# A change to a kernel

A Trainium2 kernel in raw Bass. Each change is traced through the code before it is run; then its result is given, and at the end why.

## The inputs

From the reference program:

~~~python
kernel_name = 'mk_metaformer_d4_conv_nhwc256_r4_ac9c43'
~~~

The reference program's inputs, by name, type and shape:

~~~text
x: float32 [8, 32, 32, 64]
L0_ffn_Wr: float32 [64, 8]
L0_ffn_br: float32 [8]
L0_ffn_ln_g: float32 [8, 64]
L0_ffn_ln_b: float32 [8, 64]
L0_ffn_W1: float32 [8, 64, 256]
L0_ffn_b1: float32 [8, 256]
L0_ffn_W2: float32 [8, 256, 64]
L0_ffn_b2: float32 [8, 64]
L1_conv_w1: float32 [1, 1, 64, 16]
L1_conv_b1: float32 [1, 1, 1, 16]
L1_conv_w2: float32 [3, 3, 64, 16]
L1_conv_b2: float32 [1, 1, 1, 16]
L1_conv_w3: float32 [1, 1, 64, 1]
L1_conv_b3: float32 [1, 1, 1, 1]
L1_ffn_Wr: float32 [64, 8]
L1_ffn_br: float32 [8]
L1_ffn_ln_g: float32 [8, 64]
L1_ffn_ln_b: float32 [8, 64]
L1_ffn_W1: float32 [8, 64, 256]
L1_ffn_b1: float32 [8, 256]
L1_ffn_W2: float32 [8, 256, 64]
L1_ffn_b2: float32 [8, 64]
L2_conv_z1: float32 [64, 16]
L2_conv_z2: float32 [144, 16]
L2_conv_z3: float32 [16, 64]
L2_conv_bn1_bias: float32 [16]
L2_conv_bn1_weight: float32 []
L2_conv_bn2_bias: float32 [16]
L2_conv_bn2_weight: float32 []
L2_conv_bn3_bias: float32 [64]
L2_conv_bn3_weight: float32 []
L2_ffn_router_w: float32 [8, 64]
L2_ffn_w1: float32 [8, 682, 64]
L2_ffn_w2: float32 [8, 64, 682]
L2_ffn_w3: float32 [8, 682, 64]
L3_conv_weights: float32 [32, 32, 32, 32, 2]
L3_conv_pct: float32 [32, 33, 32]
L3_conv_w: float32 [32]
L3_ffn_router_w: float32 [8, 64]
L3_ffn_w1: float32 [8, 682, 64]
L3_ffn_w2: float32 [8, 64, 682]
L3_ffn_w3: float32 [8, 682, 64]
~~~

## The kernel

This version passes the check below. Parts that the changes do not touch are left out, as marked.

~~~python
import math
from contextlib import ExitStack
import numpy as np
import concourse.bass as bass
from concourse import mybir
F32 = mybir.dt.float32
F32R = mybir.dt.float32r
I32 = mybir.dt.int32
ALU = mybir.AluOpType
ACT = mybir.ActivationFunctionType
AX = mybir.AxisListType
P = 128
BATCH, SIDE, CH = 8, 32, 64
B4, B2 = 4, 2
TILES = B2 * SIDE
GROUP = 4
GROUPS = TILES // GROUP
NTOK = GROUP * P
# ... lines 19 to 40 left out
def norm_vector(nc, dve, k, ch, squared, rooted, twice=False, into=None):
# ... lines 42 to 53 left out
    scale = k.rstd
    if twice:
# ... lines 56 to 60 left out
        scale = k.mean
# ... lines 62 to 81 left out
class TurnSems:
    def __init__(self, sem):
        self.split_hi, self.split, self.turned, self.kept = (
            sem(n) for n in ("split_hi", "split", "turned", "kept"))
# ... lines 86 to 94 left out
def turn_vector(nc, dve, k, s, columns, beside_pair=None):
    def take(g, slot):
        dve.wait_ge(s.multiplied, g + 1)
        product = k.small_ps[slot][:, 0:GROUP * 2 * columns].rearrange("p (t a n) -> p t n a", a=2, n=columns)
        nc.vector.tensor_reduce(k.R[:, bass.ds(g * GROUP, GROUP), :], product, AX.X, ALU.add).then_inc(s.taken, 1)
    def split(g, slot, first):
        tiles = k.normed[:, bass.ds(g * GROUP, GROUP), :]
        if not first:
            dve.wait_ge(s.turned, g - 1)
# ... lines 104 to 131 left out
def turn_tensor(nc, pe, k, s, keep, columns):
    def turn(g, slot, first):
# ... lines 134 to 142 left out
        last.then_inc(s.turned, 1)
    def product(g, slot, first):
# ... lines 145 to 162 left out
def turn_scalar(nc, act, k, s, keep, columns, before_pair=None):
    def step(g, slot, first):
        act.wait_ge(s.turned, g + 1)
        if keep:
            nc.scalar.copy(k.T[:, bass.ds(g * NTOK, NTOK)], k.turn_ps[slot][:, :]).then_inc(s.kept, 1)
        if columns:
            if not first:
                act.wait_ge(s.multiplied, g - 1)
            nc.scalar.copy(k.ring[:, slot, :], k.turn_ps[slot][:, :]).then_inc(s.ringed, 1)
# ... lines 172 to 186 left out
def norm_turn_vector(nc, dve, k, ch, s, columns, squared, rooted, twice=False):
# ... lines 188 to 197 left out
    def scale(q, beside=None):
# ... lines 199 to 230 left out
    scale(0, beside=2)
# ... lines 232 to 259 left out
class PlainSems:
    def __init__(self, sem):
        self.turned, self.kept, self.multiplied, self.small_loaded = (
            sem(n) for n in ("turned", "kept", "multiplied", "small_loaded"))
def plain_norm_vector(nc, dve, k, ch, squared, rooted, twice):
# ... lines 265 to 273 left out
    def scale(q, beside=None):
# ... lines 275 to 295 left out
    scale(0, beside=2)
    variance(1)
    scale(1, beside=3)
# ... lines 299 to 302 left out
def plain_turn_tensor(nc, pe, k, vec, s, columns, beside=None):
    def turn(g):
# ... lines 305 to 312 left out
        last.then_inc(s.turned, 1)
    def product(g):
# ... lines 315 to 330 left out
def plain_norm_turn_scalar(nc, act, k, vec, s, squared, rooted, eps, twice):
# ... lines 332 to 343 left out
    def keep(q):
        for g in range(q * SUPERS // QUARTERS, (q + 1) * SUPERS // QUARTERS):
            act.wait_ge(s.turned, g + 1)
            nc.scalar.copy(k.T[:, g * NTOK:(g + 1) * NTOK], k.turn_ps[g % 2][:, :]).then_inc(s.kept, 1)
# ... lines 348 to 362 left out
def logits_vector(nc, ch, k, twice):
    for half in (0, 1):
        product = k.small_ps[half][:, 0:TILES // 2 * E].rearrange("p (t e) -> p t e", e=E)
        L = k.R[:, half:TILES:2, :]
        if twice:
            scale = k.root2[:, half:TILES:2].unsqueeze(2).to_broadcast([P, TILES // 2, E])
            ch.link(nc.vector.tensor_tensor(L, product, scale, ALU.mult))
        else:
            ch.link(nc.vector.tensor_copy(L, product))
def gates_vector(nc, dve, k, ch, exped, add):
    choose_vector(nc, dve, k, ch, exped, add)
    W, F, shape = k.G, k.first, [P, TILES, E]
    for one, top in ((W, k.top1), (F, k.top2)):
        ch.link(nc.vector.tensor_tensor(one[:, :, :], one[:, :, :], top[:, :].unsqueeze(2).to_broadcast(shape),
                                        ALU.mult))
    ch.link(nc.vector.tensor_tensor(W[:, :, :], W[:, :, :], F[:, :, :], ALU.add))
def choose_vector(nc, dve, k, ch, exped, add):
    L, C, F, W = k.R, k.cum, k.first, k.G
    shape = [P, TILES, E]
    def wide(t):
        return t[:, :].unsqueeze(2).to_broadcast(shape)
    if k.router_bias is not None:
        ch.link(nc.vector.tensor_tensor(L[:, :, :], L[:, :, :],
                                        k.router_bias[:, :].unsqueeze(1).to_broadcast(shape), ALU.add))
# ... lines 387 to 416 left out
def moe_stage(nc, sem, k, name):
# ... lines 418 to 420 left out
    UNITS = 4
    dram = k.dram
    halves_of = [(half, slice(half * CH, (half + 1) * CH)) for half in (0, 1)]
    with ExitStack() as ctx:
        def sb(n, shape, dt=F32):
            return ctx.enter_context(nc.sbuf_tensor(f"{name}_{n}", shape, dt))
# ... lines 427 to 439 left out
        with ExitStack() as inner:
            def sbi(n, shape, dt=F32):
                return inner.enter_context(nc.sbuf_tensor(f"{name}_{n}", shape, dt))
            def psi(n, shape):
                return inner.enter_context(nc.psum_tensor(f"{name}_{n}", shape, F32))
            raw = sbi("raw", [P, E, hid])
            plain_memory(k, psi, E)
            bias_ps = psi("bias_ps", [P, 512])
# ... lines 448 to 500 left out
        with ExitStack() as inner:
            def sbi(n, shape, dt=F32):
                return inner.enter_context(nc.sbuf_tensor(f"{name}_{n}", shape, dt))
            def psi(n):
                return inner.enter_context(nc.psum_tensor(f"{name}_{n}", [P, NTOK], F32))
            HELD = 2 * UNITS
            up_ps = [psi(f"up_ps{i}") for i in range(UNITS)]
            y_ps = [psi(f"y_ps{i}") for i in (0, 1)]
            gate_ps, out_ps = psi("gate_ps"), psi("out_ps")
            hidden = sbi("hidden", [P, HELD, NTOK])
# ... lines 511 to 514 left out
            up_done, hidden_done, down_done = (sem(f"{name}_{n}") for n in ("up_done", "hidden_done", "down_done"))
# ... lines 516 to 521 left out
            def _(pe):
                def up_step(g, n, first):
                    p, c = divmod(n, chunks)
                    for j in range(UNITS):
                        half, (_, rows) = j // 2, halves_of[j % 2]
                        if not (first and n == 0):
                            pe.wait_ge(hidden_done, UNITS * (steps * g + n - 1) + j + 1)
                        nc.tensor.matmul(up_ps[j][:, :], up_w[rows, 2 * p + half, c * P:(c + 1) * P],
# ... lines 530 to 539 left out
                def down_step(g, n, first):
                    p, c = divmod(n, chunks)
                    pe.wait_ge(hidden_done, UNITS * (steps * g + n + 1))
                    if c == 0 and not (first and p == 0):
                        pe.wait_ge(y_gated, 2 * (PAIRS * g + p))
                    for th in (0, 1):
                        for half, rows in halves_of:
                            slot = n % 2 * UNITS + 2 * half + th
                            last = nc.tensor.matmul(y_ps[th][rows, :], down[:, 2 * p + half, c, :],
                                                    hidden[:, slot, :], start=(c == 0), stop=(c == chunks - 1))
                        last.then_inc(down_done, 1)
                def turn_back(g, first):
# ... lines 552 to 554 left out
                    for i in range(GROUP):
                        for th in (0, 1):
                            at = (2 * i + th) * CH
                            last = nc.tensor.matmul(out_ps[:, at:at + CH], total[:, th, i * P:(i + 1) * P],
                                                    k.fold[:, :], start=True, stop=True)
# ... lines 560 to 576 left out
            def _(act):
                def copy_gates(g, n, first):
# ... lines 579 to 582 left out
                    nc.scalar.copy(gates[:, p % 2, th, :], gate_ps[:, :]).then_inc(gates_copied, 1)
                def super_group(g, first):
                    for n in range(steps):
# ... lines 586 to 588 left out
                        for j in range(UNITS):
                            at = (2 * p + j // 2) * chunks + c
                            act.wait_ge(up_done, UNITS * (steps * g + n) + j + 1)
                            nc.scalar.activation(hidden[:, n % 2 * UNITS + j, :], up_ps[j][:, :], ACT.Gelu,
                                                 bias=b1[:, at:at + 1], scale=1.0).then_inc(hidden_done, 1)
# ... lines 594 to 598 left out
            def _(pool):
                def super_group(g, first):
                    for n in range(steps):
# ... lines 602 to 605 left out
                        nc.gpsimd.tensor_copy(spread[:, n % 2, :, :].rearrange("p t (a c) -> p t a c", a=2),
                                              cols.unsqueeze(3).to_broadcast([P, GROUP, 2, CH]))\
# ... lines 608 to 612 left out
            def _(dve):
                def gate(g, p, first):
                    for th in (0, 1):
                        dve.wait_ge(down_done, 2 * (steps * g + p * chunks + chunks - 1) + th + 1)
                        dve.wait_ge(gates_copied, steps * g + 2 * p + th + 1)
                        if p == 0 and not first:
                            dve.wait_ge(turned_back, g)
                        target = total[:, th, :] if p == 0 else gated[:, p % 2, th, :]
                        nc.vector.scalar_tensor_tensor(target, y_ps[th][:, :], b2[:, p:p + 1], gates[:, p % 2, th, :],
                                                       ALU.add, ALU.mult).then_inc(y_gated, 1)
                    if p > 0:
                        for th in (0, 1):
                            dve.wait_ge(y_gated, 2 * (PAIRS * g + p) + th + 1)
                            if p > 1:
                                dve.wait_ge(pair_added, 2 * ((PAIRS - 2) * g + p - 2) + th + 1)
                            nc.vector.tensor_tensor(total[:, th, :], total[:, th, :], gated[:, p % 2, th, :], ALU.add)\
                                .then_inc(y_summed if p == PAIRS - 1 else pair_added, 1)
                def add(g):
                    dve.wait_ge(turned_back, g + 1)
                    x = k.X[:, bass.ds(g * 2 * GROUP, 2 * GROUP), :]
                    nc.vector.tensor_tensor(x, out_ps[:, :].rearrange("p (t c) -> p t c", c=CH), x,
                                            ALU.add).then_inc(x_added, 1)
                def super_group(g, first):
                    if not first:
                        gate(g - 1, PAIRS - 1, False)
                    gate(g, 0, first)
                    if not first:
                        add(g - 1)
                    for p in range(1, PAIRS - 1):
                        gate(g, p, first)
# ... lines 643 to 646 left out
                gate(SUPERS - 1, PAIRS - 1, False)
                add(SUPERS - 1)
TOKENS = TILES * P
SUB = 2
BLOCK = SUB * P
HELD = 26
# ... lines 653 to 658 left out
REGION = tuple((t1 - t0) * P // BLOCK + 1 for t0, t1 in RANGES)
BLOCKS = tuple(2 * (t1 - t0) * P // BLOCK + SPARES for t0, t1 in RANGES)
# ... lines 661 to 663 left out
SLOT_BLOCKS = sum(BLOCKS)
PADS = 2 * E + 2 * SPARES
ROW = CH + 2
Y_ROWS = 2 * TOKENS + PADS * BLOCK
SIZE, CHUNKS = 114, 6
UP_COLS = SIZE * CHUNKS
WEIGHT_COLS = UP_COLS + CHUNKS * CH
CONSTS = {}
def const_columns():
    at = 0
    for n, width in (("order", E), ("tri", E * E), ("region", 2 * E), ("step", 2 * E), ("numbers", max(BLOCKS)),
                     ("token", TILES), ("pad_dest", PADS * SUB)):
# ... lines 676 to 682 left out
        self.L, self.marked, self.soft, self.G, self.F, self.S, self.place = (
            sb(n, [P, TILES, E]) for n in ("L", "marked", "soft", "G", "F", "S", "place"))
# ... lines 685 to 694 left out
def sparse_stage(nc, sem, k, name):
    dram = k.dram
    blocks_of_rows = k.slots.rearrange("(b p j) c -> b p j c", p=P, j=SUB)
    with ExitStack() as ctx:
        def sb(n, shape, dt=F32):
            return ctx.enter_context(nc.sbuf_tensor(f"{name}_{n}", shape, dt))
# ... lines 701 to 703 left out
        block_expert, block_place = sb("block_expert", [P, SLOT_BLOCKS], I32), sb("block_place", [P, SLOT_BLOCKS], I32)
        weights = sb("weights", [P, WEIGHTS, WEIGHT_COLS])
        pads = sb("pads", [P, PADS, SUB, ROW])
# ... lines 707 to 713 left out
        with ExitStack() as inner:
            def sbi(n, shape, dt=F32):
                return inner.enter_context(nc.sbuf_tensor(f"{name}_{n}", shape, dt))
            def psi(n, shape):
                return inner.enter_context(nc.psum_tensor(f"{name}_{n}", shape, F32))
            turn_ps = [psi(f"turn_ps{i}", [P, NTOK]) for i in (0, 1)]
            small_ps = [[psi(f"small_ps{h}{half}", [P, 512]) for half in (0, 1)] for h in (0, 1)]
            before_ps, all_ps = psi("before_ps", [P, 512]), psi("all_ps", [P, 512])
# ... lines 722 to 731 left out
            turned, kept, multiplied, placed, rows_set = (
                sem(f"{name}_{n}") for n in ("turned", "kept", "multiplied", "placed", "rows_set"))
            token, pad_dest = r.const("token"), r.const("pad_dest").rearrange("p (r j) -> p r j", j=SUB)
# ... lines 735 to 737 left out
            def _(dve):
                ch = Chain(dve, vec)
                k.at = ch.at
                def over_channels(t, n):
                    return t.unsqueeze(2).to_broadcast([P, n, CH])
# ... lines 743 to 752 left out
                def scale(i):
# ... lines 754 to 758 left out
                def choose(h):
# ... lines 760 to 764 left out
                    order = r.const("order").unsqueeze(1).to_broadcast([P, n, E])
                    def wide(t):
                        return t.unsqueeze(2).to_broadcast([P, n, E])
# ... lines 768 to 774 left out
                    for half in (0, 1):
                        product = small_ps[h][half][:, t0 // 2 * E:t1 // 2 * E].rearrange("p (t e) -> p t e", e=E)
                        ch.link(nc.vector.tensor_copy(r.L[:, t0 + half:t1:2, :], product))
# ... lines 778 to 818 left out
                def table(h):
# ... lines 820 to 822 left out
                    ch.link(nc.vector.tensor_scalar(r.count[:, :], r.count[:, :], 1.0 / BLOCK, None, ALU.mult))
                    ch.link(nc.vector.tensor_tensor(short, numbers[:, 0:m].unsqueeze(1).to_broadcast([P, E, m]),
                                                    r.count[:, :].unsqueeze(2).to_broadcast([P, E, m]), ALU.is_lt))
                    ch.link(nc.vector.tensor_reduce(r.blocks[:, :], short, AX.X, ALU.add))
                    square = r.wide[:, 0:E * E].rearrange("p (e f) -> p e f", e=E)
                    ch.link(nc.vector.tensor_tensor(square, r.const("tri").rearrange("p (e f) -> p e f", e=E),
                                                    r.blocks[:, :].unsqueeze(1).to_broadcast([P, E, E]), ALU.mult))
# ... lines 830 to 834 left out
                    ch.link(nc.vector.tensor_tensor(past, numbers[:, 0:nb].unsqueeze(1).to_broadcast([P, E, nb]),
                                                    r.starts[:, :].unsqueeze(2).to_broadcast([P, E, nb]), ALU.is_ge))
                    ch.link(nc.vector.tensor_tensor(weighed, past,
                                                    r.steps[:, :].unsqueeze(2).to_broadcast([P, E, nb]), ALU.mult))
# ... lines 839 to 849 left out
                scale(0)
                variance(1)
                scale(1)
# ... lines 853 to 864 left out
                scale(2)
# ... lines 866 to 869 left out
                scale(3)
# ... lines 871 to 876 left out
            def _(sp):
                for half in (0, 1):
                    sp.dma_start(router[half * CH:(half + 1) * CH, :], dram[f"{name}_router"])\
# ... lines 880 to 885 left out
                for h in (0, 1):
                    sp.wait_ge(vec, k.at[f"ends{h}"])
                    _, ends = nc.values_load_multi_w_load_instructions(
                        pad_slot[0:1, h, :], engines=(mybir.EngineType.SP,), min_val=0,
                        max_val=(ALL_BLOCKS - 1) * BLOCK,
                        skip_runtime_bounds_check_because="a region holds every token and a block more")
                    for e in range(E):
                        sp.dma_start(k.slots[bass.ds(ends[e], BLOCK), :].rearrange("(p j) c -> p (j c)", j=SUB),
# ... lines 894 to 896 left out
            def _(pe):
                def turn(g):
# ... lines 899 to 908 left out
                    last.then_inc(turned, 1)
                def product(h, g):
                    pe.wait_ge(kept, g + 1)
                    for i in range(GROUP):
                        pair = g * GROUP + i
                        for half in (0, 1):
                            rows_of = slice(half * CH, (half + 1) * CH)
                            last = nc.tensor.matmul(small_ps[h][half][:, pair * E:(pair + 1) * E],
# ... lines 917 to 930 left out
                for h in (0, 1):
                    turn(groups[h][0])
                    for g in groups[h]:
                        if g + 1 in groups[h]:
                            turn(g + 1)
                        product(h, g)
                    counts(h)
            @block.scalar
            def _(act):
# ... lines 940 to 943 left out
                def take_root(i):
                    t0, t1 = PARTS[i]
                    act.wait_ge(vec, k.at[f"var{i}"])
                    nc.scalar.activation(root[:, t0:t1], var[:, t0:t1], ACT.Sqrt, bias=k.eps_t[:, :], scale=1.0 / CH)\
                        .then_inc(rooted, 1)
                def keep(i):
                    t0, t1 = PARTS[i]
                    for g in range(t0 // (2 * GROUP), t1 // (2 * GROUP)):
                        act.wait_ge(turned, g + 1)
                        if g >= 2:
                            act.wait_ge(multiplied, g - 1)
                        nc.scalar.copy(ring[:, g % 2, :], turn_ps[g % 2][:, :]).then_inc(kept, 1)
                def lay_rows(i):
                    t0, t1 = PARTS[i]
                    act.wait_ge(vec, k.at[f"normed{i}"])
                    for c in (0, 1):
                        nc.scalar.copy(rows[c][:, t0:t1, 0:CH], k.D[:, t0:t1, :]).then_inc(rows_set, 1)
# ... lines 961 to 974 left out
                exponents(0)
                square(2)
                take_root(2)
                square(3)
                take_root(3)
                keep(2)
                keep(3)
                lay_rows(2)
                lay_rows(3)
                exponents(1)
            @block.gpsimd
            def _(pool):
                pool.wait_ge(rows_set, 4)
                for c in (0, 1):
                    pool.wait_ge(vec, k.at[f"slots0{c}"])
                    for tile in range(*RANGES[0]):
                        store_row(0, c, tile)
                pool.wait_ge(rows_set, 8)
        with ExitStack() as inner:
            def sbi(n, shape, dt=F32):
                return inner.enter_context(nc.sbuf_tensor(f"{name}_{n}", shape, dt))
# ... lines 996 to 1007 stand in the diff
            x_loaded = [sem(f"{name}_x_loaded{i}") for i in range(HELD)]
            w_loaded = [sem(f"{name}_w_loaded{i}") for i in range(WEIGHTS)]
            y_stored = [sem(f"{name}_y_stored{i}") for i in range(HELD)]
            first_back = sem(f"{name}_first_back")
            x_turned, x_copied, up_done, silu_done, hidden_done = (
                sem(f"{name}_{n}") for n in ("x_turned2", "x_copied", "up_done", "silu_done", "hidden_done"))
            down_done, y_kept, folded, y_ready = (
                sem(f"{name}_{n}") for n in ("down_done", "y_kept", "folded", "y_ready"))
            weights_of = dram[f"{name}_weights"]
            back = [source.rearrange("(p t) c -> p t c", p=P)
                    for source in (k.results[0:TOKENS, :], k.results[TOKENS:2 * TOKENS, :])]
            back_to = (k.D, second)
            TAIL = 6
            tail = [(SPLIT + i * (TILES - SPLIT) // TAIL, SPLIT + (i + 1) * (TILES - SPLIT) // TAIL)
                    for i in range(TAIL)]
            tail_back = [sem(f"{name}_tail_back{i}") for i in range(TAIL)]
            summed = [sem(f"{name}_summed{c}") for c in (0, 1)]
            X_LEAD = 2
            block = inner.enter_context(nc.Block())
            @block.sync
            def _(sp):
# ... lines 1029 to 1033 left out
                def load_x(place, b):
                    if b >= HELD:
                        sp.wait_ge(y_stored[b % HELD], 2 * 16 * (b // HELD))
# ... lines 1037 to 1039 left out
                    sp.dma_start(xin[:, b % HELD, :, :].rearrange("p j c -> p (j c)"),
                                 blocks_of_rows[bass.ds(place, 1), :, :, :].rearrange("b p j c -> p (b j c)"))\
                        .then_inc(x_loaded[b % HELD], 16)
# ... lines 1043 to 1053 left out
                for first in range(0, SLOT_BLOCKS, TURN):
                    experts = registers(block_expert, first, TURN)
                    places = registers(block_place, first + X_LEAD, min(TURN, SLOT_BLOCKS - first - X_LEAD))
                    for b in range(first, first + TURN):
                        load_weights(experts[b - first], b)
                        if b + X_LEAD < SLOT_BLOCKS:
                            load_x(places[b - first], b + X_LEAD)
                    if first + TURN == SLOT_BLOCKS - TURN:
                        for b in range(BLOCKS[0]):
                            sp.wait_ge(y_stored[b], 2 * 16)
                        for c in (0, 1):
                            sp.dma_start(back_to[c][:, 0:SPLIT, :], back[c][:, 0:SPLIT, :]).then_inc(first_back, 16)
                for b in range(HELD):
                    sp.wait_ge(y_stored[b], 2 * 16 * (SLOT_BLOCKS // HELD))
                for i, (t0, t1) in enumerate(tail):
                    for c in (0, 1):
                        sp.dma_start(back_to[c][:, t0:t1, :], back[c][:, t0:t1, :]).then_inc(tail_back[i], 16)
            @block.gpsimd
            def _(pool):
                for t in range(*RANGES[1]):
                    for c in (0, 1):
                        store_row(1, c, t)
                for b in range(SLOT_BLOCKS):
                    pool.wait_ge(y_ready, b + 1)
                    for j in range(SUB):
                        nc.gpsimd.indirect_dma_start(
                            k.results,
                            bass.IndirectOffsetOnAxis(xin[:, b % HELD, j, CH + 1:CH + 2].bitcast(I32), 0),
                            yout[:, b % HELD, j, :], None).then_inc(y_stored[b % HELD], 16)
# ... lines 1083 to 1111 stand in the diff
                    last.then_inc(down_done, 1)
                def fold(b):
                    pe.wait_ge(y_kept, b + 1)
                    if b > 0:
                        pe.wait_ge(y_ready, b)
                    for j in range(SUB):
                        last = nc.tensor.matmul(out_ps[:, j * CH:(j + 1) * CH],
                                                y_half[:, b % 2, j * P:(j + 1) * P], k.fold[:, :],
                                                start=True, stop=True)
                    last.then_inc(folded, 1)
                turn_x(0)
# ... lines 1123 to 1137 stand in the diff
            @block.scalar
# ... lines 1139 to 1187 stand in the diff
                        if c:
                            dve.wait_ge(summed[0], n + 1)
                        nc.vector.tensor_tensor(k.X[:, t0:t1, :], k.X[:, t0:t1, :], back_to[c][:, t0:t1, :], ALU.add)\
                            .then_inc(summed[c], 1)
                dve.wait_ge(first_back, 32)
                add(0, SPLIT)
                for i, (t0, t1) in enumerate(tail):
                    n = i + 1
                    dve.wait_ge(tail_back[i], 32)
                    add(t0, t1)
                dve.wait_ge(summed[1], TAIL + 1)
def dct_stage(nc, sem, k):
    QUADS = 4
    CG = CH // QUADS
    with ExitStack() as ctx:
        def sb(n, shape, dt=F32):
            return ctx.enter_context(nc.sbuf_tensor(f"dct_{n}", shape, dt))
        def psum(n):
            return ctx.enter_context(nc.psum_tensor(f"dct_{n}", [P, 4, P], F32))
        k.sq = sb("sq", [P, TILES, CH])
        k.mean, k.var, k.root, k.rstd = (sb(n, [P, TILES]) for n in ("mean", "var", "root", "rstd"))
        normed = sb("normed", [P, B2, CH, SIDE])
# ... lines 1210 to 1224 left out
        def copy(engine, wait, start):
            for j in range(start, 8, 2):
                wait(w_done, j + 1)
                b2, q = banks[j]
                engine(cols[:, b2, 4 * q:4 * q + 4, :], w_ps[j % 4][:, :, :]).then_inc(copied[start], 1)
# ... lines 1230 to 1242 left out
        def _(dve):
# ... lines 1244 to 1247 left out
            copy(nc.vector.tensor_copy, dve.wait_ge, 0)
# ... lines 1249 to 1253 left out
        def _(act):
            norm_scalar(nc, act, k, k.at, vec, squared, rooted, k.eps_c[:, :])
            copy(nc.scalar.copy, act.wait_ge, 1)
            move(nc.scalar.copy, act.wait_ge, 1)
# ... lines 1258 to 1277 left out
def sht_stage(nc, sem, k):
    M8, M4, L8, L4 = 8, 4, 8, 4
    RI = 2
# ... lines 1281 to 1283 left out
    with ExitStack() as ctx:
        def sb(n, shape, dt=F32):
            return ctx.enter_context(nc.sbuf_tensor(f"sht_{n}", shape, dt))
# ... lines 1287 to 1299 left out
        with ExitStack() as inner:
            def sbi(n, shape, dt=F32):
                return inner.enter_context(nc.sbuf_tensor(f"sht_{n}", shape, dt))
# ... lines 1303 to 1308 left out
            def _(sp):
                for half in (0, 1):
                    r = slice(half * CH, (half + 1) * CH)
# ... lines 1312 to 1345 left out
        with ExitStack() as inner:
            def sbi(n, shape, dt=F32):
                return inner.enter_context(nc.sbuf_tensor(f"sht_{n}", shape, dt))
# ... lines 1349 to 1396 left out
            def _(act):
                for m8 in range(M8 + 1):
                    if m8 < M8:
                        copy_spec(nc.scalar.copy, act.wait_ge, m8, (2, 3))
                    if m8 >= 1:
# ... lines 1402 to 1405 left out
                        nc.scalar.copy(mixed[:, n % 2, :, :], mixed_ps[n % 2][:, :, :]).then_inc(mixed_copied, 1)
# ... lines 1407 to 1438 left out
        with ExitStack() as inner:
            def sbi(n, shape, dt=F32):
                return inner.enter_context(nc.sbuf_tensor(f"sht_{n}", shape, dt))
            def psi(n, shape):
                return [inner.enter_context(nc.psum_tensor(f"sht_{n}{i}", shape, F32)) for i in (0, 1)]
            back = sbi("back", [P, MODES, B2, RI * SIDE])
            lat = sbi("lat", [P, B2, SIDE, RI, MODES])
            turned = sbi("modes", [P, 2, 4, P])
            lat_ps, turn_ps, out_ps = (psi("lat_ps", [P, 4, B2, RI, SIDE]), psi("modes_ps", [P, 4, P]),
                                       psi("out_ps", [P, 4, P]))
# ... lines 1449 to 1463 left out
            def _(pe):
# ... lines 1465 to 1483 left out
                def fourier(j):
# ... lines 1485 to 1487 left out
                    for i in range(4):
                        last = nc.tensor.matmul(out_ps[j % 2][:, i, :], turned[:, j % 2, i, :], inverse[:, :],
# ... lines 1490 to 1498 left out
            def _(act):
                for m8 in range(0, M8):
                    act.wait_ge(lat_done, m8 + 1)
                    for b2 in range(B2):
                        last = nc.scalar.copy(lat[:, b2, :, :, 4 * m8:4 * m8 + 4].rearrange("p o r m -> p m r o"),
                                              lat_ps[m8 % 2][:, :, b2])
                    last.then_inc(lat_copied, 1)
                for j in range(8):
# ... lines 1507 to 1509 left out
                    nc.scalar.copy(turned[:, j % 2], turn_ps[j % 2][:, :, :]).then_inc(modes_copied, 1)
            @block.vector
            def _(dve):
                for j in range(8):
                    dve.wait_ge(out_done, j + 1)
                    x = k.X[:, 8 * j:8 * j + 8, :].rearrange("p t c -> p (t c)")
                    nc.vector.tensor_tensor(x, out_ps[j % 2][:, :, :].rearrange("p a b -> p (a b)"), x, ALU.add)\
                        .then_inc(out_added, 1)
def dconv_stage(nc, sem, k):
# ... lines 1519 to 1521 left out
    with ExitStack() as ctx:
        def sb(n, shape, dt=F32):
            return ctx.enter_context(nc.sbuf_tensor(f"dc_{n}", shape, dt))
        k.T = sb("T", [P, TILES * P], F32R)
        T_im = k.T[:, :].rearrange("p (a h b w) -> p a h b w", a=B2, h=SIDE, b=B4)
        after = sb("after", [P, B2, SIDE, B4, SIDE])
# ... lines 1528 to 1539 left out
        with ExitStack() as inner:
            def sbi(n, shape, dt=F32):
                return inner.enter_context(nc.sbuf_tensor(f"dc_{n}", shape, dt))
# ... lines 1543 to 1586 left out
            def _(dve):
# ... lines 1588 to 1590 left out
                ch.link(nc.vector.tensor_copy(scan[:, 0, :], k.fold[:, :]))
                ch.link(nc.vector.memset(scan[:, 1, :], 0.0), "scan0")
                for i in range(STEPS):
                    dve.wait_ge(mapped, 2 * i + 1)
                    ch.link(nc.vector.tensor_copy(scan_t[:, :], map_ps[:, 0:P]), f"turned{i}")
# ... lines 1596 to 1599 left out
                for copy in (0, 1):
                    ch.link(nc.vector.tensor_copy(first[0][:, copy, :], scan[:, 0, :]))
                    ch.link(nc.vector.tensor_tensor(first[1][:, copy, :], scan[:, 0, :],
                                                    first[0][:, copy, :].bitcast(F32), ALU.subtract))
# ... lines 1604 to 1621 left out
            def _(pe):
                pe.wait_ge(loaded, N_LOADS * 16)
                for i in range(STEPS):
# ... lines 1625 to 1627 left out
                    pe.wait_ge(vec, k.at[f"turned{i}"])
# ... lines 1629 to 1641 left out
        with ExitStack() as inner:
            def sbi(n, shape, dt=F32):
                return inner.enter_context(nc.sbuf_tensor(f"dc_{n}", shape, dt))
# ... lines 1645 to 1658 left out
            def _(pool):
# ... lines 1660 to 1663 left out
                for g in range(STEPS - 1):
                    for j in (0, 1):
                        for edge, shape in ((fresh[j][g][:, 0:SIDE:SIDE - 1, :], [96, 2, PAD]),
                                            (fresh[j][g][:, 1:SIDE - 1, 0:PAD:PAD - 1], [96, SIDE - 2, 2])):
                            nc.gpsimd.tensor_copy(edge, nil[:, :].unsqueeze(2).to_broadcast(shape))\
# ... lines 1669 to 1722 left out
            def _(act):
                def put(out, in_, bias):
                    return nc.scalar.activation(out, in_, ACT.Relu, bias=bias, scale=1.0)
                act.wait_ge(bordered[0], 1)
                with act.Fori(0, B4) as i:
                    fill_before(act, put, 0, i)
                    for g in range(STEPS - 1):
                        for j in (0, 1):
                            act.wait_ge(parts_ready[j], (STEPS - 1) * i + g + 1)
                            centre = fresh[j][g][32:64, :, 1:SIDE + 1]
                            nc.scalar.copy(fresh[j][g][0:32, 1:SIDE, 1:SIDE + 1], centre[:, 0:SIDE - 1, :])
                            nc.scalar.copy(fresh[j][g][64:96, 0:SIDE - 1, 1:SIDE + 1], centre[:, 1:SIDE, :])\
# ... lines 1735 to 1758 left out
        with ExitStack() as inner:
            out_ps = [inner.enter_context(nc.psum_tensor(f"dc_out_ps{j}", [P, 8, CH], F32)) for j in (0, 1)]
# ... lines 1761 to 1763 left out
            def _(pe):
                for n in range(TILES // 8):
                    if n >= 2:
                        pe.wait_ge(added, n - 1)
                    for i in range(8):
                        b2, h = divmod(8 * n + i, SIDE)
                        last = nc.tensor.matmul(out_ps[n % 2][:, i, :], after[:, b2, h].rearrange("p b w -> p (b w)"),
# ... lines 1771 to 1773 left out
            def _(dve):
                for n in range(TILES // 8):
                    dve.wait_ge(done, n + 1)
                    x = k.X[:, 8 * n:8 * n + 8, :]
                    nc.vector.tensor_tensor(x, out_ps[n % 2][:, :, :], x, ALU.add).then_inc(added, 1)
# ... lines 1779 to 1791 left out
    def step(self, engine, issue, after=None):
# ... lines 1793 to 1842 left out
        self.tt(out, y, y, ALU.mult, after=[("vector", self.t.count["vector"])])
# ... lines 1844 to 1848 left out
        self.stt(b, y, 0.15, b, ALU.is_lt, ALU.mult, after=self.own())
        self.stt(out, a, 0.5, b, ALU.mult, ALU.add, after=self.own())
# ... lines 1851 to 1862 left out
        self.tt(n, n, p, ALU.mult, after=self.own())
# ... lines 1864 to 1868 left out
        self.rec(inverse, n, after=self.own())
        self.tt(factor, factor, inverse, ALU.mult, after=self.own())
# ... lines 1871 to 1880 left out
        self.tt(factor, factor, a, ALU.mult, after=self.own())
# ... lines 1882 to 1925 left out
        last = [start, start]
# ... lines 1927 to 1952 left out
        self.tt(sq, s, s, ALU.mult, after=self.own())
# ... lines 1954 to 1957 left out
        A, S = ALU.add, ALU.mult
# ... lines 1959 to 1983 left out
        self.act(a, a, ACT.Tanh, scale=0.5)
# ... lines 1985 to 2027 left out
        self.tt(bU, den, bY, S, after=own())
        self.stt(bU, ca, bm, bU, S, A, after=own())
        self.ts(n, bm, 2.0, S, -1.0, A, after=own())
        self.ts(al, bU, m2, S, -1.0, S, after=own())
        self.stt(al, mU, n, al, S, A, after=own())
        self.ts(be, mU, b2, S, after=own())
        self.tt(be, bU, be, ALU.subtract, after=own())
        self.tt(d, b2, m2, S, after=own())
        self.stt(d, bm, -2.0, d, S, A, after=own())
        self.ts(d, d, 1.0, A, TINY, ALU.max, after=own())
        self.rec(d, d, after=own())
        self.ts(d, d, 2.0, S, after=own())
        self.ts(al, al, d, S, after=own())
        self.ts(be, be, d, S, after=own())
# ... lines 2042 to 2046 left out
        self.tt(at, at, r_un, S, after=own())
        self.ts(at, at, ib, S, after=own())
        uL, bL, LL, f = r_un, self.tmp(), self.tmp(), self.tmp()
        self.tt(uL, ca, mU, S, after=own())
        self.tt(LL, den, y2, S, after=own())
        self.tt(f, ca, dx, S, after=own())
        self.tt(LL, LL, f, A, after=own())
        self.tt(LL, LL, den, S, after=own())
        self.tt(LL, LL, uL, A, after=own())
        self.tt(f, al, bU, S, after=own())
        self.stt(LL, f, 2.0, LL, S, A, after=own())
        self.tt(f, be, mU, S, after=own())
        self.stt(LL, f, 2.0, LL, S, A, after=own())
        self.ts(bL, al, b2, S, after=own())
        self.stt(bL, be, bm, bL, S, A, after=own())
        self.tt(f, al, bL, S, after=own())
        self.tt(LL, LL, f, A, after=own())
        self.ts(f, al, bm, S, after=own())
        self.stt(f, be, m2, f, S, A, after=own())
        self.tt(f, f, be, S, after=own())
        self.tt(LL, LL, f, A, after=own())
        self.ts(LL, LL, TINY, ALU.max, after=own())
        self.tt(bL, bL, bU, A, after=own())
        self.rec(e, ib, after=own())
        self.tt(ca_mu, ca, be, A, after=own())
# ... lines 2072 to 2074 left out
        self.act(be, mU, ACT.Tanh, scale=e)
        self.rec(f, mU, after=own())
        self.tt(at, at, f, S, after=own())
# ... lines 2078 to 2095 left out
        self.tt(w1, self.over_t(bias, c), self.over_c(al, c), S, after=own())
        self.tt(w2, self.over_t(mu, c), self.over_c(ca_mu, c), S, after=own())
        self.tt(w1, w1, w2, A, after=own())
        self.tt(Y, Y, w1, A, after=own())
        self.squares(y2, Y, w1)
        self.root(n_out, y2)
        self.ts(factor, y2, 0.0, S, 1.0, A, after=own())
# ... lines 2103 to 2109 left out
def hyper_stage(nc, sem, k):
    dram = k.dram
    K9 = 3 * 2 * (CMID + 1)
    with ExitStack() as ctx:
        def sb(n, shape, dt=F32):
            return ctx.enter_context(nc.sbuf_tensor(f"hyp_{n}", shape, dt))
        def psum(n, shape):
            return ctx.enter_context(nc.psum_tensor(f"hyp_{n}", shape, F32))
# ... lines 2118 to 2169 left out
        def _(pool):
# ... lines 2171 to 2177 left out
            nc.gpsimd.tensor_copy(shifted[:, :, :, :].rearrange("p a d n -> p (a d n)"),
                                  nil.to_broadcast([K9, 2 * 3 * NTOK])).then_inc(zeroed, 1)
# ... lines 2180 to 2257 left out
        def windows(me, eng, t):
            if me == "tensor":
# ... lines 2260 to 2268 left out
                def product(g):
# ... lines 2270 to 2286 left out
            if me == "scalar":
                for g in range(GROUPS):
# ... lines 2289 to 2292 left out
                    for dx in range(3):
                        dst = shifted[:, g % 2, dx, :].rearrange("p (r w) -> p r w", w=SIDE)
                        a, z = max(0, 1 - dx), min(SIDE, SIDE + 1 - dx)
                        nc.scalar.copy(dst[:, :, a:z], src[:, :, a + dx - 1:z + dx - 1]).then_inc(win_copied, 1)
# ... lines 2297 to 2346 left out
def program(nc, dram, scratch, slots, results, out):
    with ExitStack() as ctx:
        def sb(n, shape, dt=F32):
            return ctx.enter_context(nc.sbuf_tensor(n, shape, dt))
        def sem(n):
            return ctx.enter_context(nc.semaphore(n))
# ... lines 2353 to 2356 left out
        k.fold = sb("fold", [P, CH])
        k.eps_t, k.eps_c = sb("eps_t", [P, 1]), sb("eps_c", [P, 1])
        x_loaded, consts_set, stored = sem("x_loaded"), sem("consts_set"), sem("stored")
        with nc.Block() as block:
            @block.sync
            def _(sp):
                sp.dma_start(k.X[:, :, :], dram["x"]).then_inc(x_loaded, 16)
                sp.dma_start(k.ident[:, :], dram["ident"]).then_inc(x_loaded, 16)
                sp.dma_start(k.fold[:, :], dram["fold"]).then_inc(x_loaded, 16)
# ... lines 2366 to 2489 left out
~~~

## The check

Each version is built for the chip and then run in the instruction-level simulator with its race detector on. The run must end, and the outputs must be finite and agree with the reference within bounds. A version can fail by a data race, a semaphore race, a deadlock, NaN or inf, wrong values, a read of memory that it has not written, or a refusal by the build. The simulator fills memory that was never written with NaN and refuses most reads of bytes that still belong to an earlier tile. The race detector takes semaphore waits and drains, with what follows from them, as order. Queue order serves between TensorE's matmuls and transposes, except in the row-tile case below; on another engine it does not order a compute instruction's write after an earlier compute instruction's read, whatever the distance. It also counts as data races, when nothing orders them, two engines on one PSUM bank and 32-partition quadrant, reads included; two matmuls from different row tiles of one tiling mode into one bank and quadrant; and two Pool instructions in which different Q7 cores both read or both write the same 16 partitions, the cores being counted from each operand's start partition. A wait on an engine's compute instruction covers its earlier compute instructions. Most reads of SBUF or PSUM bytes last written under another tensor's name are refused, padding included.

## Change 1, to the kernel above

~~~diff
--- before.py
+++ after.py
@@ -996,12 +996,12 @@
             def psi(n):
                 return inner.enter_context(nc.psum_tensor(f"{name}_{n}", [P, 512], F32))
             PAIRS_C = CHUNKS // 2
-            up_ps = [[psi(f"up_ps{w}{i}") for i in (0, 1)] for w in (0, 1)]
-            x_ps, out_ps = psi("x_ps"), psi("out_ps")
-            y_ps = [psi(f"y_ps{i}") for i in (0, 1)]
+            up_ps = [[psi(f"up_ps{w}{c}") for c in range(PAIRS_C)] for w in (0, 1)]
+            y_ps, ends_ps = psi("y_ps"), psi("ends_ps")
+            x_ps, out_ps = ends_ps[0:CH, 0:BLOCK], ends_ps[:, BLOCK:BLOCK + SUB * CH]
             xin = sbi("xin", [P, HELD, SUB, ROW])
             turned = sbi("turned", [P, 2, BLOCK])
-            silu = sbi("silu", [P, 2, 2 * BLOCK])
+            silu = sbi("silu", [P, PAIRS_C, 2 * BLOCK])
             hidden = sbi("hidden", [P, 2, PAIRS_C, 2 * BLOCK])
             y_half = sbi("y_half", [P, 2, BLOCK])
             yout = sbi("yout", [P, HELD, SUB, CH])
@@ -1083,29 +1083,33 @@
             @block.tensor
             def _(pe):
                 def turn_x(b):
+                    if b >= 4:
+                        pe.wait_ge(y_ready, b - 3)
                     pe.wait_ge(x_loaded[b % HELD], 16 * (b // HELD + 1))
                     for j in range(SUB):
-                        last = nc.tensor.transpose(x_ps[0:CH, j * P:(j + 1) * P], xin[:, b % HELD, j, 0:CH],
+                        last = nc.tensor.transpose(x_ps[:, j * P:(j + 1) * P], xin[:, b % HELD, j, 0:CH],
                                                    k.ident[:, :])
                     last.then_inc(x_turned, 1)
                 def up(b, c):
                     n = PAIRS_C * b + c
-                    if n >= 2:
-                        pe.wait_ge(hidden_done, n - 1)
+                    if n >= PAIRS_C:
+                        pe.wait_ge(hidden_done, n - PAIRS_C + 1)
                     for chunk in (2 * c, 2 * c + 1):
                         for w in (0, 1):
                             rows_of = slice(w * CH, (w + 1) * CH)
-                            last = nc.tensor.matmul(up_ps[w][n % 2][0:SIZE,
-                                                                    chunk % 2 * BLOCK:(chunk % 2 + 1) * BLOCK],
+                            last = nc.tensor.matmul(up_ps[w][c][0:SIZE,
+                                                             chunk % 2 * BLOCK:(chunk % 2 + 1) * BLOCK],
                                                     weights[rows_of, b % WEIGHTS, chunk * SIZE:(chunk + 1) * SIZE],
                                                     turned[rows_of, b % 2, :], start=True, stop=True)
                     last.then_inc(up_done, 1)
                 def downs(b):
                     pe.wait_ge(hidden_done, PAIRS_C * (b + 1))
+                    if b > 0:
+                        pe.wait_ge(y_kept, b)
                     for c in range(CHUNKS):
                         half = c % 2
                         col = UP_COLS + c * CH
-                        last = nc.tensor.matmul(y_ps[b % 2][half * CH:(half + 1) * CH, 0:BLOCK],
+                        last = nc.tensor.matmul(y_ps[half * CH:(half + 1) * CH, 0:BLOCK],
                                                 weights[0:SIZE, b % WEIGHTS, col:col + CH],
                                                 hidden[0:SIZE, b % 2, c // 2, c % 2 * BLOCK:(c % 2 + 1) * BLOCK],
                                                 start=(c < 2), stop=(c >= CHUNKS - 2))
@@ -1123,15 +1127,16 @@
                 for b in range(SLOT_BLOCKS):
                     pe.wait_ge(x_copied, b + 1)
                     pe.wait_ge(w_loaded[b % WEIGHTS], 16 * (b // WEIGHTS + 1))
-                    up(b, 0)
-                    up(b, 1)
+                    for c in range(PAIRS_C):
+                        up(b, c)
                     if b + 1 < SLOT_BLOCKS:
                         turn_x(b + 1)
-                    if b >= 2:
-                        fold(b - 2)
-                    up(b, 2)
                     if b >= 1:
                         downs(b - 1)
+                    if b >= 2:
+                        if b + 1 < SLOT_BLOCKS:
+                            pe.wait_ge(x_copied, b + 2)
+                        fold(b - 2)
                 downs(SLOT_BLOCKS - 1)
                 fold(SLOT_BLOCKS - 2)
                 fold(SLOT_BLOCKS - 1)
@@ -1139,49 +1144,49 @@
             def _(act):
                 def copy_x(b):
                     act.wait_ge(x_turned, b + 1)
-                    nc.scalar.copy(turned[0:CH, b % 2, :], x_ps[0:CH, 0:BLOCK])
-                    nc.scalar.copy(turned[CH:P, b % 2, :], x_ps[0:CH, 0:BLOCK]).then_inc(x_copied, 1)
+                    nc.scalar.copy(turned[0:CH, b % 2, :], x_ps)
+                    nc.scalar.copy(turned[CH:P, b % 2, :], x_ps).then_inc(x_copied, 1)
+                def gate(b):
+                    act.wait_ge(folded, b + 1)
+                    if b >= HELD:
+                        act.wait_ge(y_stored[b % HELD], 2 * 16 * (b // HELD))
+                    for j in range(SUB):
+                        last = nc.scalar.activation(yout[:, b % HELD, j, :], out_ps[:, j * CH:(j + 1) * CH],
+                                                    ACT.Copy, scale=xin[:, b % HELD, j, CH:CH + 1])
+                    last.then_inc(y_ready, 1)
                 copy_x(0)
                 for b in range(SLOT_BLOCKS):
                     for c in range(PAIRS_C):
                         n = PAIRS_C * b + c
                         act.wait_ge(up_done, n + 1)
-                        if n >= 2:
-                            act.wait_ge(hidden_done, n - 1)
-                        nc.scalar.activation(silu[0:SIZE, n % 2, :], up_ps[0][n % 2][0:SIZE, :],
+                        if n >= PAIRS_C:
+                            act.wait_ge(hidden_done, n - PAIRS_C + 1)
+                        nc.scalar.activation(silu[0:SIZE, c, :], up_ps[0][c][0:SIZE, :],
                                              ACT.Silu).then_inc(silu_done, 1)
-                        if c == 1 and b + 1 < SLOT_BLOCKS:
-                            copy_x(b + 1)
+                    if b + 1 < SLOT_BLOCKS:
+                        copy_x(b + 1)
+                    if b >= 2:
+                        gate(b - 2)
+                gate(SLOT_BLOCKS - 2)
+                gate(SLOT_BLOCKS - 1)
             @block.vector
             def _(dve):
                 def keep_y(b):
                     dve.wait_ge(down_done, b + 1)
                     if b >= 2:
                         dve.wait_ge(folded, b - 1)
-                    nc.vector.tensor_copy(y_half[:, b % 2, :], y_ps[b % 2][:, 0:BLOCK]).then_inc(y_kept, 1)
-                def gate(b):
-                    dve.wait_ge(folded, b + 1)
-                    if b >= HELD:
-                        dve.wait_ge(y_stored[b % HELD], 2 * 16 * (b // HELD))
-                    product = out_ps[:, 0:SUB * CH].rearrange("p (j c) -> p j c", j=SUB)
-                    nc.vector.tensor_tensor(yout[:, b % HELD, :, :], product,
-                                            xin[:, b % HELD, :, CH].unsqueeze(2).to_broadcast([P, SUB, CH]),
-                                            ALU.mult).then_inc(y_ready, 1)
+                    nc.vector.tensor_copy(y_half[:, b % 2, :], y_ps[:, 0:BLOCK]).then_inc(y_kept, 1)
                 for b in range(SLOT_BLOCKS):
-                    if b >= 2:
-                        keep_y(b - 2)
                     for c in range(PAIRS_C):
                         n = PAIRS_C * b + c
                         dve.wait_ge(silu_done, n + 1)
                         if c == 0 and b >= 2:
                             dve.wait_ge(down_done, b - 1)
-                        nc.vector.tensor_tensor(hidden[0:SIZE, b % 2, c, :], silu[0:SIZE, n % 2, :],
-                                                up_ps[1][n % 2][0:SIZE, :], ALU.mult).then_inc(hidden_done, 1)
-                        if c == 1 and b >= 2:
-                            gate(b - 2)
-                for b in (SLOT_BLOCKS - 2, SLOT_BLOCKS - 1):
-                    keep_y(b)
-                    gate(b)
+                        nc.vector.tensor_tensor(hidden[0:SIZE, b % 2, c, :], silu[0:SIZE, c, :],
+                                                up_ps[1][c][0:SIZE, :], ALU.mult).then_inc(hidden_done, 1)
+                    if b >= 1:
+                        keep_y(b - 1)
+                keep_y(SLOT_BLOCKS - 1)
                 n = 0
                 def add(t0, t1):
                     for c in (0, 1):
~~~

### Trace

1. Diff hunks in order.
 - PSUM and SBUF: `up_ps` becomes 2 x 3 banks; one `y_ps` bank; one `ends_ps` bank holds `x_ps` (partitions 0-63, columns 0-255) and `out_ps` (128 partitions, columns 256-383). `silu` grows from 2 to 3 slots.
 - PE `turn_x`: new wait on `y_ready`, and `x_ps` is now a view.
 - PE `up`: ring of 3, wait `n - PAIRS_C + 1`. PE `downs`: single `y_ps`, new wait on `y_kept`.
 - PE loop: three ups, turn_x, downs, then a wait on `x_copied` and the fold.
 - ACT: `gate` arrives with two `ACT.Copy` activations; the silu slot is `c`; `copy_x` comes after all three silus.
 - DVE: `gate` goes; `keep_y(b - 1)` comes after the hidden products.

2. Space. Each `psi` is [P, 512] fp32, 2 KiB, one bank. The count is 6 + 1 + 1 = 8, the Trainium skill's eight banks exactly, as before (4 + 2 + 2). BLOCK = 2 * 128 = 256, so `ends_ps` uses columns 0-383 of 512. `silu` grows by 512 * 4 = 2048 bytes per partition; the total cannot be formed from the printed lines.

3. Can PE write `ends_ps` while ACT reads the other region? Both regions share quadrants 0 and 1, so the Trainium skill's PSUM page makes any overlap a collision, even on different columns. The writers are turn_x and fold; the readers are copy_x and gate.
 For turn_x(b+1) in trip b, the earlier copy_x(b) is finished, because the trip opens with `pe.wait_ge(x_copied, b + 1)`. The latest fold issued is fold(b-3), in trip b-1, and its reader gate(b-3) brings `y_ready` to b-2. turn_x(b+1) waits `y_ready` for (b+1)-3 = b-2. First trips: b=2 runs turn_x(3) without the wait, but fold(0) comes only later in that trip; b=3 runs turn_x(4), waiting for 1, which is gate(0). Middle trip b=30: turn_x(31) waits 28, gate(27), and fold(27) was the last fold. The wait is exact.

4. Can fold(b-2) meet copy_x(b+1)? `if b + 1 < SLOT_BLOCKS: pe.wait_ge(x_copied, b + 2)` stands ahead of it, and copy_x(b+1) brings `x_copied` to b+2. Both copies are covered: the increment is on the second, and a wait on an engine's compute instruction covers its earlier compute instructions. In the last trip no turn_x was issued, and the opening wait already had every copy. Can fold meet an earlier gate? `if b > 0: pe.wait_ge(y_ready, b)` inside fold(b) means gate(b-1) has finished. The final two folds use that same line. ACT's two readers share one engine, and neither writes PSUM.

5. Written bits in the shared bank. fold uses `start=True`, clearing the bank's bits on its quadrants; the transposes there do not accumulate across instructions, and each fold matmul is start and stop together. Nothing open is lost. Transposes and folds both contract over 128 partitions, so no second row tile appears in that bank.

6. `up_ps[w][c]`: block b, pair c has n = 3b + c, and the previous user is n-3. Its ACT reader is silu(n-3), its DVE reader hidden(n-3). `pe.wait_ge(hidden_done, n - PAIRS_C + 1)` asks n-2 completions, which include hidden(n-3), itself behind silu(n-3). n=3 waits 1; n=30 waits 28. The two row tiles w=0 and w=1 write separate banks. ACT reads bank 0 and DVE bank 1, so they do not share one. DVE sees up's data through `silu_done`, which follows `up_done`.

7. `silu` slot c: ACT rewrites it after `act.wait_ge(hidden_done, n - PAIRS_C + 1)`, so hidden(n-3) has read it. `hidden[b % 2]`: downs(b-2) was its last reader and `dve.wait_ge(down_done, b - 1)` is exactly that count. `turned[(b+1) % 2]`: last read by up(b-1); copy_x(b+1) waits x_turned b+2, an increment on a PE instruction issued after those matmuls.

8. Single `y_ps`. downs(b) overwrites what keep_y(b-1) reads; `if b > 0: pe.wait_ge(y_kept, b)` is completion of keep_y(b-1). downs(0) needs none. The accumulation of six chunks lies in two halves of 64 partitions, different quadrants, with start on c=0 and c=1. `y_half[b % 2]`: keep_y(b) waits `folded` b-1, that is fold(b-2), its last reader.

9. Does the order of queues form a cycle? Trip 0: PE ups, turn_x(1); ACT three silus, copy_x(1); DVE three products, no keep_y. Trip 1: ups wait hidden_done 1 to 3; turn_x(2); downs(0) waits hidden_done 3, met. DVE does hidden 3-5, then keep_y(0) on down_done 1. Trip 2: downs(1) waits y_kept 1, met by DVE trip 1; then x_copied 4, from ACT trip 2 after its silus, which need only this trip's ups; fold(0) needs y_kept 1. ACT then does gate(0) on folded 1. DVE c=0 needs down_done 1, and keep_y(1) needs down_done 2.
 Trip b generally: keep_y(b-1) wants fold(b-3), from PE trip b-1; turn_x(b+1) wants gate(b-3), ACT trip b-1. Every edge points to an earlier trip or to earlier work of the same trip.
 Tail: downs(S-1) waits y_kept S-1, keep_y(S-2), DVE's last trip; fold(S-2) needs it too; then keep_y(S-1), gate(S-2), fold(S-1), gate(S-1). It ends.

10. ACT stalls for storage: gate(b), b >= 26, waits `2 * 16 * (b // HELD)` on `y_stored[b % HELD]`. At b=26 that is 32, both stores of block 0, which need only y_ready 1. No later ACT work is required. SP's wait on weights is in lines left out; the turn_x, downs and fold lags in blocks are unchanged.

11. Operands of the new gate. `ACT.Copy` on fp32 PSUM to fp32 SBUF, with `scale=xin[:, b % HELD, j, CH:CH + 1]`, a [P, 1] SBUF operand, a per-partition scale that the Trainium skill's ScalarE page allows. No bias is named, so it stays the default, as Silu's does. The product equals the removed DVE multiply. xin was loaded under x_loaded, waited by turn_x(b), which precedes the fold waited here. Reload of the xin slot waits y_stored, after the gate. `last.then_inc(y_ready, 1)` covers both j; `y_ready` gets one increment per block, so Pool and PE counts hold. Slices of the views `x_ps` and `out_ps` have partition ranges 0-63 and 0-127.

12. Weighing: no fault found. The riskiest access is fold writing `ends_ps` near ACT's copy_x and gate; `pe.wait_ge(x_copied, b + 2)` together with fold's y_ready wait closes it, and turn_x's `b - 3` closes the reverse. Residual risk: the 2 KiB SBUF growth and the builder's handling of a Copy with a pointer scale. The forecast is a pass.

Verdict before the run: it passes the check (chance of passing: 88 in 100).

### Result

The version passed the check. It also gave the right result on a Trainium2 chip.

## Why change 1 passed

A near version failed with a data race:

~~~text
PsumBankConflict: PSUM bank conflict (core 0): Activation READ(ffn2_ends_ps) and the earlier PE WRITE(ffn2_ends_ps) both use PSUM bank 7, partitions 0-31, and nothing orders them: the earlier instruction is PE instruction #3054 and engine Activation is only synchronized with PE instructions through #3046.
Prior Instruction I-13617 :  PE Matmult out=[dt.float32@ffn2_ends_ps_set+320:[[512, 128], [1, 64]]] in=[dt.float32@fold_set:[[64, 128], [1, 64]], dt.float32@ffn2_y_half_set+128:[[512, 128], [1, 128]]] start_tensor_calc=True stop_tensor_calc=True tile_size=(128, 128) tile_position=(0, 0)  update:S[ffn2_folded]++1
[cut]
~~~

From that version to this one:

~~~diff
--- before.py
+++ after.py
@@ -1135,4 +1135,6 @@
                         downs(b - 1)
                     if b >= 2:
+                        if b + 1 < SLOT_BLOCKS:
+                            pe.wait_ge(x_copied, b + 2)
                         fold(b - 2)
                 downs(SLOT_BLOCKS - 1)
~~~

The change puts `x_ps` and `out_ps` into one bank, `ends_ps`. The Trainium skill's PSUM page lets no two engines access one bank and quadrant at once, different columns included. So PE's `fold(b - 2)` must not run while ACT's `copy_x(b + 1)` reads `x_ps`. In the PE loop the transpose for b + 1 is issued before that fold, and without a wait the fold may start while ACT is still copying.

The line that prevents this is `pe.wait_ge(x_copied, b + 2)` ahead of `fold(b - 2)`. The increment sits on the second of the two copies, so both are finished.

The near version lacks that wait. Its message names an Activation READ and an earlier PE WRITE of `ffn2_ends_ps`, bank 7, partitions 0-31. The PE instruction writes from column 320 with `fold_set` and updates `ffn2_folded`: it is a fold's second matmul (256 + 64). ACT was synchronized with PE only through #3046, short of #3054. The reading instruction is not printed; likely it is a `copy_x` copy, which waits only on `x_turned`.

The opposite direction, `turn_x` against `gate`, is kept by `pe.wait_ge(y_ready, b - 3)`. The full version passed in the simulator and gave the right result on the chip.

The trace in hindsight. The forecast was right. Step 4 decided it: it quoted the wait on `x_copied` and counted copy_x(b+1) to b+2, the lines the near version lacks. Step 3's lag also holds: turn_x(b+1) waits b-2, the count that gate(b-3) leaves. Step 10's "No later ACT work is required" stands: block 0's stores follow Pool's `pool.wait_ge(y_ready, b + 1)`, and gate(0) precedes gate(26) on ACT. SP's weight wait was left out, as that step says. The pass settles the doubts on the SBUF growth and on `ACT.Copy` with a pointer scale.

To carry over. When two PSUM regions with different reader and writer engines are merged into one bank, check each engine's accesses, reads included, against every other engine's accesses to the whole bank and quadrant, not only to its own columns, and find for each pair the order that waits and drains, with what follows from them, give.
